# A change to a kernel

A Trainium2 kernel in raw Bass. Each change is traced through the code before it is run; then its result is given, and at the end why.

## The kernel

This version passes the check below. Parts that the changes do not touch are left out, as marked.

~~~python
from contextlib import ExitStack
import concourse.bass as bass
from concourse import mybir
F32 = mybir.dt.float32
F32R = mybir.dt.float32r
U32 = mybir.dt.uint32
I32 = mybir.dt.int32
ACT = mybir.ActivationFunctionType
ALU = mybir.AluOpType
AX = mybir.AxisListType
P = 128
B, T, D = 2, 2048, 256
KD = D // P
TS = 512
NS = T // TS
NJ = TS // P
# ... lines 17 to 25 left out
NCT = DI // P
NR = 4
MLP_W = 2 * KD * P + D
MP_IN, MP_OUT = 2 * KD * P, D
MP_VEC = MP_IN + MP_OUT
MP_CS = MP_VEC + 8
# ... lines 32 to 43 left out
def mm3(pe, out, w, x, first=True, last=True):
# ... lines 45 to 48 left out
class Phase:
# ... lines 50 to 55 left out
    def clear(self):
        first = self.pool[0].num
# ... lines 58 to 63 left out
    act.activation(out, x, ACT.Ln, bias=eps).then_inc(ph[name + "_ln"], 1)
    need(act, ph, **{name + "_ln": 1})
    act.activation(out, out, ACT.Exp, scale=-0.5).then_inc(ph[name], 1)
def program(nc, xT, table, gla_w, gla_wo, wbc, moe0, ffn0, moe1, mamba, a_dram, outT):
    ctx = ExitStack()
    with ctx:
        pool = [ctx.enter_context(nc.semaphore(f"sig{i}")) for i in range(118)]
        assert [s.num for s in pool] == list(range(pool[0].num, pool[0].num + len(pool)))
        def sb(name, shape, dt=F32, where=ctx):
            return where.enter_context(nc.sbuf_tensor(name, shape, dt))
        bank = ctx.enter_context(nc.psum_tensor("bank", [P, 8, TS], F32))
        tab = sb("tab", [P, TABLE_W])
        def col(name):
            a, b = _cols[name]
            return tab[:, a:b]
# ... lines 79 to 91 left out
        ea_drams = tuple(nc.dram_tensor(f"ea_scratch{b}", (HM, T), F32, kind="Internal").ap() for b in range(B))
# ... lines 93 to 123 left out
def places(dve, p, n0, E, NG, one, pick, comb, ranks, sums, tmp, past, numbers, count, found, base, out):
# ... lines 125 to 132 left out
    blocks, upto_b, first, starts, parts = (count[:, i] for i in range(5))
# ... lines 134 to 178 left out
def layer0(nc, pool, bank, xT, gla_w, gla_wo, ffn0, m_dram, ffn_dram, wi_dram, wo_dram, acc_dram, moe0, rows_dram,
           sorted_dram, disp, swdge, col, colk):
    G = B * NS
# ... lines 182 to 185 left out
    MLP, RF = MLP_W, 3
    with ExitStack() as own:
        def sb(name, shape, dt=F32):
            return own.enter_context(nc.sbuf_tensor("l0_" + name, shape, dt))
        w_hi, w_lo = sb("gw_hi", [P, KD, 768], F32R), sb("gw_lo", [P, KD, 768], F32R)
        wo_hi, wo_lo = sb("gwo_hi", [P, KD, D], F32R), sb("gwo_lo", [P, KD, D], F32R)
        state = sb("state", [P, 2, D])
# ... lines 193 to 195 left out
        ph = Phase(nc, pool)
# ... lines 197 to 241 left out
        x_tok = xo[:].rearrange("p k t -> p (k t)").rearrange("p (j d) -> p j d", d=D)
# ... lines 243 to 248 left out
        s_raw, s_out = sb("s_raw", [P, MP_CS]), sb("s_out", [P, 2 * MLP], F32R)
        ph = Phase(nc, pool)
# ... lines 251 to 253 left out
        def done(eng, name, g, per=1):
            if g >= 0:
                eng.wait_ge(ph[name], (g + 1) * per)
        def has(g):
            return 0 <= g < G
# ... lines 259 to 277 left out
        BEATS = range(-1, G + 2)
        with nc.Block(no_gpsimd_drain=True) as block:
            @block.sync
            def _(sp):
# ... lines 282 to 317 left out
                for k in BEATS:
                    a, c, f = k, k - 1, k - 2
                    fetch(split_of(k, 0))
                    if has(k - 3):
                        bb, ts = at(k - 3)
# ... lines 323 to 331 left out
                    if has(a + 1) and a >= 0:
                        bb, ts = at(a + 1)
# ... lines 334 to 352 left out
                bb, ts = at(G - 1)
# ... lines 354 to 575 left out
            def _(act):
# ... lines 577 to 600 left out
                def high(n):
# ... lines 602 to 606 left out
                    act.activation(s_out[:, 0:w], s_raw[:, 0:w], ACT.Copy).then_inc(ph["high"], 1)
                def tanh_gate(f, t):
# ... lines 609 to 611 left out
                    act.activation(su[:, n % 2], bank[:, 4, :], ACT.Tanh, scale=0.5).then_inc(ph["th"], 1)
                def hidden_high(f, t):
# ... lines 614 to 616 left out
                    act.activation(u_hi[:, n % 2], su[:, n % 2], ACT.Copy).then_inc(ph["u_hi"], 1)
                def high_part(out, src):
                    return act.activation(out, src, ACT.Copy)
                for k in BEATS:
                    a, c, f = k, k - 1, k - 2
                    if has(a):
# ... lines 623 to 625 left out
                        act.activation(lowrank, bank[0:LR, 4, :], ACT.Copy).then_inc(ph["rank"], 1)
# ... lines 627 to 629 left out
                        act.activation(rt["gate"][:], lg[:, :, E0:2 * E0], ACT.Tanh, scale=0.5).then_inc(ph["rgate"], 1)
                    high(split_of(k, 0))
                    if has(a):
# ... lines 633 to 636 left out
                        act.activation(g_l[:], bank[:, 4, :], ACT.Abs, bias=col("gk_b")).then_inc(ph["absz"], 1)
                        done(act, "absz", a)
                        act.activation(g_l[:], g_l[:], ACT.Exp, scale=-1.0).then_inc(ph["e1"], 1)
                        done(act, "xt", a)
                        done(act, "yms", a - 2)
                        act.activation(xo[:].rearrange("p k t -> p (k t)"),
                                       bank[:, 4:6, :].rearrange("p j d -> p (j d)"), ACT.Copy).then_inc(ph["x_tok"], 1)
                        done(act, "v_ps", a)
                        done(act, "o_ps", (a - 2) * NC0 + NC0 - 1)
                        act.activation(v[:, a % 2].rearrange("p j d -> p (j d)"),
                                       bank[:, 4:6, :].rearrange("p j d -> p (j d)"), ACT.Copy).then_inc(ph["v"], 1)
# ... lines 648 to 653 left out
                    if has(a):
                        done(act, "gate_ps", a)
                        done(act, "og", a - 2)
                        act.activation(sgate[:, a % 2], bank[:, 4:6, :], ACT.Tanh, scale=0.5).then_inc(ph["tgate"], 1)
                    if has(f):
                        tanh_gate(f, 0)
                    if has(c):
                        done(act, "hms", c)
                        act.activation(hs[:], bank[:, 6:8, :], ACT.Ln, bias=col("eps6")).then_inc(ph["hr_ln"], 1)
                    if has(a):
                        done(act, "e1", a)
                        act.activation(g_l[:], g_l[:], ACT.Ln, bias=1.0).then_inc(ph["l1"], 1)
                    if has(c):
                        exp_of(hs[:], "hr", c)
                    if has(a):
# ... lines 669 to 671 left out
                        act.activation(eb[:], cum[:], ACT.Exp, scale=1.0 / GNORM).then_inc(ph["eb"], 1)
# ... lines 673 to 680 left out
                    if has(a):
                        done(act, "ke", a - 1)
                        act.activation(enb[:], cum[:], ACT.Exp, scale=-1.0 / GNORM).then_inc(ph["enb"], 1)
                        done(act, "rest", a)
                        act.activation(rest[:], rest[:], ACT.Exp, scale=1.0 / GNORM).then_inc(ph["el"], 1)
# ... lines 686 to 721 left out
            def _(pl):
                def masked(c, n):
# ... lines 724 to 726 left out
                    pl.tensor_tensor(qb[:, n % 4], qe[:, n * CH:(n + 1) * CH].unsqueeze(1).broadcast_to([P, H0, CH]),
                                     col("headmask").unsqueeze(2).broadcast_to([P, H0, CH]), ALU.mult).then_inc(ph["qb"], 1)
# ... lines 729 to 745 left out
                def low(n):
# ... lines 747 to 752 left out
                    pl.tensor_tensor(s_out[:, w:2 * w], s_raw[:, 0:w], s_out[:, 0:w].bitcast(F32), ALU.subtract).then_inc(ph["low"], 1)
# ... lines 754 to 783 left out
            def _(dve):
                def advance(c, n):
# ... lines 786 to 788 left out
                    if n == NC0 - 1 and c % NS == NS - 1:
                        dve.memset(state[:, (n + 1) % 2], 0.0).then_inc(ph["state"], 1)
                    else:
                        dve.scalar_tensor_tensor(state[:, (n + 1) % 2], state[:, n % 2],
                                                 eb[:, (n + 1) * CH - 1:(n + 1) * CH], um[:, n % 2],
                                                 ALU.mult, ALU.add).then_inc(ph["state"], 1)
                def core(c, j):
# ... lines 796 to 799 left out
                    dve.tensor_tensor(am[:], bank[:, 6, :].rearrange("p (h c) -> p h c", h=H0),
                                      col("causal64").unsqueeze(1).broadcast_to([P, H0, CH]), ALU.mult).then_inc(ph["am"], 1)
# ... lines 802 to 833 left out
                def wide(t):
                    return t.broadcast_to([P, NJ, E0])
# ... lines 836 to 851 left out
                def choose(a):
# ... lines 853 to 860 left out
                    dve.tensor_tensor(rt["bi"][:, :, 0:E0], rt["pr"][:, :, 0:E0],
                                      col("bias0").unsqueeze(1).broadcast_to([P, NJ, E0]), ALU.add).then_inc(ph["biased"], 1)
                    dve.tensor_tensor(rt["sh"][:, :, 0:E0], rt["pr"][:, :, 0:E0],
                                      col("scale0").unsqueeze(1).broadcast_to([P, NJ, E0]), ALU.mult).then_inc(ph["scaled"], 1)
# ... lines 865 to 873 left out
                    io = col("iota")[:, 0:E0].unsqueeze(1).broadcast_to([P, NJ, E0])
                    js = slice(a * NJ, (a + 1) * NJ)
# ... lines 876 to 906 left out
                def decay_sum(a):
# ... lines 908 to 917 left out
                    dve.tensor_tensor(rest[:].rearrange("p (c t) -> p c t", c=NC0),
                                      c3[:, :, CH - 1:CH].broadcast_to([P, NC0, CH]), c3, ALU.subtract).then_inc(ph["rest"], 1)
                def out_norm(c):
                    done(dve, "hr", c)
                    done(dve, "yms", c - 1)
# ... lines 923 to 955 left out
                def attention_sum(c):
# ... lines 957 to 960 left out
                    dve.tensor_tensor(base[:, c % 3], bank[:, 0:2, :], base[:, c % 3], ALU.add).then_inc(ph["acc"], 1)
# ... lines 962 to 964 left out
                def scale_out(n):
                    if n is None or n < NT - 1:
                        return
                    if n == NT - 1:
                        done(dve, "low", n - 1)
                        dve.memset(s_raw[:], 0.0).then_inc(ph["s_zero"], 1)
# ... lines 971 to 977 stand in the diff
                    scale_out(split_of(k, 0))
                    if has(c):
                        core(c, 1)
# ... lines 981 to 1025 left out
                    if has(f):
                        done(dve, "down", f * NT + NT - 1)
                        dve.tensor_tensor(base[:, f % 3], bank[:, 6:8, :], base[:, f % 3], ALU.add).then_inc(ph["evac"], 1)
# ... lines 1029 to 1037 left out
def experts(nc, pool, bank, moe0, sorted_dram, out_dram, disp, col):
# ... lines 1039 to 1041 left out
    with ExitStack() as own:
        def sb(name, shape, dt=F32, where=own):
            return where.enter_context(nc.sbuf_tensor("ex_" + name, shape, dt))
        gu_hi, gu_lo = sb("gu_hi", [P, E0, KD, GU], F32R), sb("gu_lo", [P, E0, KD, GU], F32R)
        wd_hi, wd_lo = sb("wd_hi", [HH, E0, 2, D], F32R), sb("wd_lo", [HH, E0, 2, D], F32R)
        RG = 4
        with ExitStack() as setup:
            raw = sb("raw", [P, RG, 2 * KD * P], F32, setup)
# ... lines 1050 to 1053 left out
            def tile_of(i, k):
                return raw[:, i % RG, 2 * k * P:2 * (k + 1) * P].rearrange("p (m c) -> p m c", m=2)[:, :, 0:E0 * Q]\
                    .rearrange("p m (e f) -> p m e f", e=E0)
            with nc.Block(no_gpsimd_drain=True) as block:
                @block.sync
                def _(sp):
                    for i in range(NI):
                        if i >= RG:
                            sp.wait_ge(ph["low"], 2 * (i - RG + 1))
                        sp.dma_start(raw[:, i % RG, :], moe0[i, :, 0:2 * KD * P]).then_inc(ph[f"raw{i % RG}"], 16)
# ... lines 1064 to 1068 left out
                def _(act):
                    for i in range(NI):
                        act.wait_ge(ph[f"raw{i % RG}"], (i // RG + 1) * 16)
                        for k in range(KD):
                            act.activation(columns(gu_hi, i, k), tile_of(i, k), ACT.Copy).then_inc(ph["high"], 1)
                        if i % NI2 == NI2 - 1:
                            h = i // NI2
                            act.wait_ge(ph[f"down{h}"], NI2 * 16)
                            act.activation(wd_hi[:, :, h, :], wd_raw[:, :, h, :], ACT.Copy).then_inc(ph["down_high"], 1)
# ... lines 1078 to 1089 left out
        with ExitStack() as blocks:
# ... lines 1091 to 1096 left out
            XT, UG, HT, OUT = 0, 2, 4, 6
            ph = Phase(nc, pool)
            def done(eng, name, n):
                if n >= 0:
                    eng.wait_ge(ph[name], n + 1)
            def has(n):
                return 0 <= n < NB
            def rows(n):
                return slice(n * P, (n + 1) * P)
            BEATS = range(-2, NB + 3)
            with nc.Block(no_gpsimd_drain=True) as block:
# ... lines 1108 to 1125 left out
                def _(pe):
                    expert = {}
                    def turn(n):
                        pe.wait_ge(ph[f"x{n % RX}"], (n // RX + 1) * 16)
                        done(pe, "x_lo", n - 2)
                        for k in range(KD):
                            i = pe.transpose(bank[:, XT + n % 2, k * P:(k + 1) * P], x[:, n % RX, k * P:(k + 1) * P], col("ident"))
# ... lines 1133 to 1178 left out
                def _(act):
# ... lines 1180 to 1184 left out
                    def tanh(n):
                        done(act, "gu", n)
                        done(act, "gated", n - 2)
                        act.activation(th[:, n % 2], bank[:, UG + n % 2, 0:IN0], ACT.Tanh, scale=0.5).then_inc(ph["th"], 1)
# ... lines 1189 to 1193 left out
                    def out(n):
# ... lines 1195 to 1197 left out
                        act.activation(y[:, n % RO], bank[:, OUT + n % 2, 0:D], ACT.Copy).then_inc(ph["y"], 1)
# ... lines 1199 to 1233 left out
def front(nc, pool, bank, wbc, acc_dram, rows_out, sorted_dram, f_dram, a_drams, ea_drams, dec_dram, disp, disp1, swdge,
          st, x_all, col, colk):
    G = B * NS
    NG = NS * NJ
    with ExitStack() as own:
        def sb(name, shape, dt=F32):
            return own.enter_context(nc.sbuf_tensor("fr_" + name, shape, dt))
# ... lines 1241 to 1243 left out
        ph = Phase(nc, pool)
        with nc.sbuf_tensor("fr_bc_raw", [P, KD, D], F32) as w_raw, nc.Block(no_gpsimd_drain=True) as block:
            @block.sync
            def _(sp):
                sp.dma_start(w_raw[:], wbc).then_inc(ph["raw"], 16)
                sp.wait_ge(ph["raw"], 16)
# ... lines 1250 to 1263 left out
        RA = 3
        acc = sb("acc", [P, RA, KD, TS])
# ... lines 1266 to 1279 left out
        ph = Phase(nc, pool)
        def done(eng, name, g, per=1):
            if g >= 0:
                eng.wait_ge(ph[name], (g + 1) * per)
        def has(g):
            return 0 <= g < G
# ... lines 1286 to 1295 left out
        BEATS = range(G + 2)
        SCATTER = {NS + 2: (0, 5), NS + 3: (5, 10), NS + 4: (10, NG)}
        with nc.Block(no_gpsimd_drain=True) as block:
            @block.sync
            def _(sp):
                def fetch(g):
                    bb, ts = at(g)
                    if g >= RA:
                        sp.wait_ge(ph[f"kept{g % RA}"], g // RA * 16)
                    sp.dma_start(acc[:, g % RA], acc_dram[bb, :, :, ts]).then_inc(ph[f"acc{g % RA}"], 16)
                fetch(0)
                n = sorted_dram.shape[0] // 4
                for i in range(4):
                    sp.dma_start(sorted_dram[i * n:(i + 1) * n].rearrange("(p r) d -> p r d", p=P),
                                 zeros[:].unsqueeze(1).broadcast_to([P, n // P, D])).then_inc(ph["cleared"], 16)
                for k in BEATS:
# ... lines 1312 to 1314 left out
                    if has(c):
                        bb, ts = at(c)
                        done(sp, "base", c)
                        sp.dma_start(acc_dram[bb, :, :, ts], acc[:, c % RA]).then_inc(ph[f"kept{c % RA}"], 16)
# ... lines 1319 to 1322 left out
                        sp.dma_start(a_drams[bb][:, ts], a_log).then_inc(ph["a_out"], 16)
                        sp.dma_start(ea_drams[bb][:, ts], absz).then_inc(ph["a_out"], 16)
# ... lines 1325 to 1526 left out
            def _(dve):
                for k in BEATS:
# ... lines 1529 to 1591 left out
                    if has(c):
# ... lines 1593 to 1602 left out
                        dve.tensor_tensor(dt, lnu, d, ALU.add).then_inc(ph["sp"], 1)
# ... lines 1604 to 1622 left out
                        dve.tensor_tensor(rest.rearrange("p (j t) -> p j t", j=NJ),
                                          a3[:, :, P - 1:P].broadcast_to([HM, NJ, P]), a3, ALU.subtract).then_inc(ph["rest"], 1)
                        done(dve, "cb_ps", c)
                        dve.tensor_tensor(st["cb"][:, js, :], bank[:, 4, :].rearrange("p (j t) -> p j t", j=NJ),
                                          col("causal128").unsqueeze(1).broadcast_to([P, NJ, P]), ALU.mult).then_inc(ph["cb"], 1)
# ... lines 1628 to 1640 left out
def experts1(nc, pool, bank, moe1, sorted_dram, rows_out, acc_dram, disp1, swdge, x_all, col):
    G = B * NS
    NI = moe1.shape[0]
    GU, HH, Q = 2 * IN1, IN1, 8
    N = B * NB1
    NG = NS * NJ
    with ExitStack() as own:
        def sb(name, shape, dt=F32, where=own):
            return where.enter_context(nc.sbuf_tensor("ey_" + name, shape, dt))
        gu_hi, gu_lo = sb("gu_hi", [P, NE, KD, GU], F32R), sb("gu_lo", [P, NE, KD, GU], F32R)
        wd_hi, wd_lo = sb("wd_hi", [HH, NE, D], F32R), sb("wd_lo", [HH, NE, D], F32R)
        RG = 4
        with ExitStack() as setup:
            raw = sb("raw", [P, RG, 2 * KD * P], F32, setup)
# ... lines 1655 to 1660 left out
            with nc.Block(no_gpsimd_drain=True) as block:
                @block.sync
                def _(sp):
                    for i in range(NI):
                        if i >= RG:
                            sp.wait_ge(ph["low"], 2 * (i - RG + 1))
                        sp.dma_start(raw[:, i % RG, :], moe1[i, :, 0:2 * KD * P]).then_inc(ph[f"raw{i % RG}"], 16)
# ... lines 1668 to 1670 left out
                def _(act):
                    for i in range(NI):
                        act.wait_ge(ph[f"raw{i % RG}"], (i // RG + 1) * 16)
                        for k in range(KD):
                            act.activation(columns(gu_hi, i, k), tile_of(i, k), ACT.Copy).then_inc(ph["high"], 1)
                    act.wait_ge(ph["down"], NI * 16)
                    act.activation(wd_hi[:], wd_raw[:], ACT.Copy).then_inc(ph["down_high"], 1)
# ... lines 1678 to 1693 left out
        acc = sb("acc", [P, 2, KD, TS])
        ring = x_all[:, 0:4 * NJ, :].rearrange("p (a j c) d -> p a j c d", a=2, c=2)
        z = x_all[:, 4 * NJ:5 * NJ, :]
        IN, UG, HT, OUT, SUM = 0, 2, 4, 5, 6
        ph = Phase(nc, pool)
        def done(eng, name, n, per=1):
            if n >= 0:
                eng.wait_ge(ph[name], (n + 1) * per)
        def has(n):
            return 0 <= n < N
# ... lines 1704 to 1708 left out
        BEATS = range(-2, N + 3)
# ... lines 1710 to 1712 left out
        with nc.Block(no_gpsimd_drain=True) as block:
            @block.sync
            def _(sp):
                def fetch(g):
                    bb, ts = at(g)
                    if g >= 2:
                        sp.wait_ge(ph[f"kept{g % 2}"], g // 2 * 16)
                    sp.dma_start(acc[:, g % 2], acc_dram[bb, :, :, ts]).then_inc(ph[f"acc{g % 2}"], 16)
                def keep(g):
                    bb, ts = at(g)
                    done(sp, "sum", g)
                    sp.dma_start(acc_dram[bb, :, :, ts], acc[:, g % 2]).then_inc(ph[f"kept{g % 2}"], 16)
# ... lines 1725 to 1749 left out
            def _(pe):
# ... lines 1751 to 1773 left out
                def down(n):
# ... lines 1775 to 1777 left out
                    o = bank[:, OUT, 0:D]
# ... lines 1779 to 1783 left out
                def rows_turned(g):
                    done(pe, "sum", g - 1)
# ... lines 1786 to 1790 left out
                for k in BEATS:
# ... lines 1792 to 1809 left out
            def _(act):
                def high(n):
                    done(act, "xt", n)
                    done(act, "gu", n - 2)
                    act.activation(x_hi[:, n % 2].rearrange("p k t -> p (k t)"), bank[:, IN + n % 2, 0:D], ACT.Copy)\
                        .then_inc(ph["x_hi"], 1)
                def tanh(n):
                    done(act, "gu", n)
                    done(act, "gated", n - 2)
                    act.activation(th[:, n % 2], bank[:, UG + n % 2, 0:HH], ACT.Tanh, scale=0.5).then_inc(ph["th"], 1)
                def hidden_high(n):
                    done(act, "ht", n)
                    done(act, "out", n - 2)
                    act.activation(h_hi[:, n % 2], bank[0:HH, HT, 0:P], ACT.Copy, scale=0.5).then_inc(ph["h_hi"], 1)
                def out(n):
# ... lines 1825 to 1827 left out
                    act.activation(y[:, n % RO], bank[:, OUT, 0:D], ACT.Copy).then_inc(ph["y"], 1)
                def first(g):
                    done(act, "turned", g - 1)
                    for j in range(NJ):
                        n = g * NJ + j
                        act.wait_ge(swdge[f"back{g % 2}{j}"], (g // 2 + 1) * 32)
                        act.activation(z[:, j], ring[:, g % 2, j, 0, :], ACT.Copy, scale=disp1["weight"][:, 0, n:n + 1])\
                            .then_inc(ph["first"], 1)
                for k in BEATS:
# ... lines 1837 to 1844 left out
                    if slice_of(k) is not None:
                        first(slice_of(k))
                for g in range(NS, G):
                    first(g)
# ... lines 1849 to 1869 left out
            def _(dve):
# ... lines 1871 to 1885 left out
                def second(g):
                    for j in range(NJ):
                        n = g * NJ + j
                        done(dve, "first", n)
                        dve.scalar_tensor_tensor(z[:, j], ring[:, g % 2, j, 1, :], disp1["weight"][:, 1, n:n + 1], z[:, j],
                                                 ALU.mult, ALU.add).then_inc(ph["z"], 1)
                def add(g):
                    dve.wait_ge(ph[f"acc{g % 2}"], (g // 2 + 1) * 16)
                    done(dve, "turned", g)
                    dve.tensor_tensor(acc[:, g % 2], bank[:, SUM:SUM + KD, :], acc[:, g % 2], ALU.add).then_inc(ph["sum"], 1)
                for k in BEATS:
# ... lines 1897 to 1918 left out
def ssm(nc, pool, bank, m_dram, wi_dram, wo_dram, a_drams, ea_drams, dec_dram, acc_dram, f_dram, outT, st, col):
    with ExitStack() as own:
        def sb(name, shape, dt=F32):
            return own.enter_context(nc.sbuf_tensor(name, shape, dt))
        b_tok, c_feat, cb, a_tok, w_tok = (st[n] for n in ("b_tok", "c_feat", "cb", "a_tok", "w_tok"))
        G = B * NS
        N, R, HALF = G * NCT, 3, NCT // 2
        wi = sb("wi", [P, R, 2 * MP_IN], F32R)
        wo = sb("wo", [P, R, MP_OUT])
        a_wide = sb("a_wide", [P, R, 2, TS])
        ea = sb("ea", [P, R, TS])
# ... lines 1930 to 1936 stand in the diff
        cv, tz = sb("cv", [P, TS]), sb("tz", [P, TS])
        xs = sb("xs", [P, 2, TS])
        zs = sb("zs", [P, NS, TS])
        x_tok, xd = sb("x_tok", [P, NJ, P]), sb("xd", [P, NJ, P])
        mt, mm = sb("mt", [P, 2, TS]), sb("mm", [P, 2, TS])
# ... lines 1942 to 1948 stand in the diff
        X, Z, XT, INTRA, INTER, UPD, OUT = 1, 0, 2, 3, 4, 5, 6
        ph = Phase(nc, pool)
        def done(eng, name, g, per=1):
            if g >= 0:
                eng.wait_ge(ph[name], (g + 1) * per)
        def landed(eng, name, g, per=16):
            eng.wait_ge(ph[f"{name}{g % R}"], (g // R + 1) * per)
        def has(g):
            return 0 <= g < N
        def step(s):
            return slice(s % NS * TS, (s % NS + 1) * TS)
        def chunk(j):
# ... lines 1961 to 1967 stand in the diff
            def _(sp):
                def weights_in(g):
                    done(sp, "zp", g - R)
# ... lines 1971 to 1976 left out
                def since_start(g):
                    done(sp, "t1", g - R)
                    t, s = g % NCT, g // NCT
                    for h in range(2):
                        src = ea_drams[s // NS][2 * t + h:2 * t + h + 1, step(s)].rearrange("o t -> (o t)")
                        sp.dma_start(ea[h * PH:(h + 1) * PH, g % R], src.partition_broadcast(PH)).then_inc(ph[f"ea{g % R}"], 16)
# ... lines 1983 to 1989 left out
                def decays(s):
                    done(sp, "state", (s - 1) * NCT - 1, NJ)
                    sp.dma_start(dec[:, s % 2], dec_dram[s * HM * NJ:(s + 1) * HM * NJ].partition_broadcast(P))                        .then_inc(ph[f"dec{s % 2}"], 16)
                def sums(s):
# ... lines 1994 to 2000 stand in the diff
                    done(sp, "inter", (NS - 1) * NCT - 1)
                    sp.dma_start(chain[:, 0], m_dram[:, :, MP_ST:MP_W].rearrange("t p c -> p t c")).then_inc(ph["init"], 16)
                inputs(0)
                weights_in(0)
                sp.dma_start(vec[:], m_dram[:, :, MP_VEC:MP_ST].rearrange("t p c -> p t c")).then_inc(ph["vec"], 16)
# ... lines 2006 to 2008 left out
                for k in range(-1, N + 1):
# ... lines 2010 to 2014 left out
                    if has(k - 1):
                        weights_out(k - 1)
                    s, t = k // NCT, k % NCT
# ... lines 2018 to 2026 stand in the diff
                keep(G - 1)
                done(sp, "kept", G - 1, 16)
            @block.tensor
            def _(pe):
                def project(g, dst, m, name):
# ... lines 2032 to 2034 left out
                    for k in range(KD):
                        a = (2 * k + m) * P
                        i = mm3(pe, bank[:, dst, :], (wi[:, g % R, a:a + P], wi[:, g % R, MP_IN + a:MP_IN + a + P]),
                                (f[:, s % 2, 0, k, :], f[:, s % 2, 1, k, :]), k == 0, k == KD - 1)
                    i.then_inc(ph[name], 1)
                def scores(g):
                    done(pe, "mm", g)
                    done(pe, "x_tok", g)
                    done(pe, "t2", g - 1)
                    for j in range(NJ):
                        for h in range(2):
                            i = pe.matmul(bank[h * PH:(h + 1) * PH, INTRA, chunk(j)], x_tok[:, j, h * PH:(h + 1) * PH],
                                          mm[:, h, chunk(j)], start=True, stop=True)
                    i.then_inc(ph["intra"], 1)
# ... lines 2049 to 2054 stand in the diff
                    i.then_inc(ph["u"], 1)
                def from_state(g):
                    done(pe, "state", g, NJ)
                    done(pe, "t1", g - 1)
                    for j in range(NJ):
                        a = g // NCT * TS + j * P
                        i = pe.matmul(bank[:, INTER, chunk(j)], before(g, j), c_feat[:, a:a + P], start=True, stop=True)
                    i.then_inc(ph["inter"], 1)
                def project_out(g):
                    t, s = g % NCT, g // NCT
# ... lines 2065 to 2086 stand in the diff
                for k in BEATS:
                    if has(k):
# ... lines 2089 to 2094 stand in the diff
                        scores(k - 1)
                        update(k - 1)
                    if k - 2 in (0, NS * NCT):
# ... lines 2098 to 2106 stand in the diff
                        turn(k)
            @block.scalar
            def _(act):
                def convolve(g):
                    s, t = g // NCT, g % NCT
                    done(act, "xp", g)
                    act.wait_ge(ph["edge"], 2 * s + (t >= HALF) + 1)
                    if s < G - 1:
                        act.activation(halo[:, t, :], bank[:, X, TS - 3:TS], ACT.Copy).then_inc(ph["halo"], 1)
                    done(act, "xs", g - 1)
                    act.activation(cv[:], bank[:, X, :], ACT.Identity, bias=taps[:, t, 4:5], scale=taps[:, t, 3:4])\
                        .then_inc(ph["c0"], 1)
                def gate(g):
                    done(act, "zp", g)
                    done(act, "zs", g - 1)
                    act.activation(tz[:], bank[:, Z, :], ACT.Tanh, scale=0.5).then_inc(ph["tz"], 1)
                def differences(g, h):
# ... lines 2124 to 2127 left out
                    for j in range(NJ):
                        i = act.activation(mt[:, h, chunk(j)], a_wide[:, g % R, h, chunk(j)], ACT.Relu,
                                           bias=a_tok[:, s * NJ + j, 2 * t + h:2 * t + h + 1], scale=-1.0)
                    if h:
                        i.then_inc(ph["arg"], 1)
                def tanh(g):
                    done(act, "tap", g, NR)
                    done(act, "x_tok", g - 1)
                    act.activation(bank[:, XT, :], cv[:], ACT.Tanh).then_inc(ph["th"], 1)
                def square(g):
                    done(act, "y", g)
                    done(act, "y2", g - 1)
                    act.activation(ys[:], y[:], ACT.Square).then_inc(ph["ys"], 1)
                def decays(g):
                    done(act, "arg", g)
                    act.activation(mt[:], mt[:], ACT.Exp, scale=-1.0).then_inc(ph["ex"], 1)
                def tokens(g):
                    done(act, "xt", g)
# ... lines 2146 to 2163 stand in the diff
                    if has(k - 3):
# ... lines 2165 to 2174 stand in the diff
            def _(pl):
                def decayed(g):
                    s = g // NCT
                    done(pl, "ex", g)
                    done(pl, "intra", g - 1)
                    pl.tensor_tensor(mm[:], mt[:], cb[:, s * NJ:(s + 1) * NJ, :].rearrange("p j t -> p (j t)")
                                     .unsqueeze(1).broadcast_to([P, 2, TS]), ALU.mult).then_inc(ph["mm"], 1)
                def to_end(g):
                    s, t = g // NCT, g % NCT
                    done(pl, "x_tok", g)
                    done(pl, "u", g - 1)
                    pl.tensor_tensor(xd[:].rearrange("p j (h c) -> p j h c", h=2),
                                     x_tok[:].rearrange("p j (h c) -> p j h c", h=2),
                                     w_tok[:, s * NJ:(s + 1) * NJ, 2 * t:2 * t + 2].unsqueeze(3)
                                     .broadcast_to([P, NJ, 2, PH]), ALU.mult).then_inc(ph["xd"], 1)
                def outputs(g):
                    done(pl, "t2", g)
                    done(pl, "t1", g)
                    done(pl, "ys", g - 1)
# ... lines 2194 to 2197 left out
                    done(pl, "out", g - 2)
                    pl.tensor_tensor(yz[:, g % 2], y[:], zs[:, g % NS], ALU.mult).then_inc(ph["yz"], 1)
                def squares(g):
                    s, t = g // NCT, g % NCT
# ... lines 2202 to 2211 stand in the diff
                        to_end(k - 1)
                    if has(k - 3):
                        outputs(k - 3)
# ... lines 2215 to 2242 stand in the diff
                        a = NR - 1 - k
                        dve.scalar_tensor_tensor(cv[:, a:TS], bank[:, X, 0:TS - a], taps[:, t, k:k + 1], cv[:, a:TS],
                                                 ALU.mult, ALU.add).then_inc(ph["tap"], 1)
                def gate(g):
# ... lines 2247 to 2249 left out
                def silu(g):
                    done(dve, "th", g)
                    done(dve, "t2", g - 2)
                    dve.scalar_tensor_tensor(xs[:, g % 2], bank[:, XT, :], 1.0, cv[:], ALU.add, ALU.mult).then_inc(ph["xs"], 1)
                def scan(g):
# ... lines 2255 to 2259 left out
                    if g >= NCT:
                        done(dve, "state", g - NCT, NJ)
                    if g == NS * NCT:
                        dve.wait_ge(ph["init"], 32)
                    for j in range(NJ):
                        if j:
                            dve.wait_ge(ph["state"], g * NJ + j)
                        after = part[:, g % 2, j, :] if j < NJ - 1 else chain[:, (s + 1) % 2, t, :]
                        if j == NJ - 1 and s % NS == NS - 1:
                            dve.sem_inc(ph["state"], 1)
                            break
                        for h in range(2):
                            hs = slice(h * PH, (h + 1) * PH)
                            d = (2 * t + h) * NJ + j
                            i = dve.scalar_tensor_tensor(after[:, hs], before(g, j)[:, hs], dec[:, s % 2, d:d + 1],
                                                         bank[:, UPD, j * P + h * PH:j * P + (h + 1) * PH], ALU.mult, ALU.add)
                        i.then_inc(ph["state"], 1)
                def own_tokens(g):
                    done(dve, "intra", g)
                    done(dve, "y", g - 2)
                    dve.scalar_tensor_tensor(t2[:, g % 2], xs[:, g % 2], vec[:, g % NCT, 5:6], bank[:, INTRA, :],
                                             ALU.mult, ALU.add).then_inc(ph["t2"], 1)
                def state_part(g):
                    done(dve, "inter", g)
# ... lines 2284 to 2322 stand in the diff
    import concourse.bacc as bacc
    from concourse.bass_utils import run_bass_kernel_spmd as run
    w = {n: np.asarray(a) for n, a in inputs.items()}
# ... lines 2326 to 2339 left out
    put("mean_di", np.full((P, P), 1.0 / DI))
    put("scan64", np.broadcast_to(f % CH != 0, (P, TS)))
    put("scan128", np.broadcast_to(f % P != 0, (P, TS)))
# ... lines 2343 to 2346 left out
    put("iota", np.broadcast_to(f[:, :NE], (P, NE)))
    put("bias0", np.broadcast_to(w["L0_ffn_extra_bias"], (P, E0)))
    put("scale0", np.broadcast_to(w["L0_ffn_extra_scale"], (P, E0)))
# ... lines 2350 to 2353 left out
    put("eps5", np.full((P, 1), 1e-5))
# ... lines 2355 to 2406 left out
~~~

## The check

Each version is built for the chip and then run in the instruction-level simulator with its race detector on. The run must end, and the outputs must be finite and agree with the reference within bounds. A version can fail by a data race, a semaphore race, a deadlock, NaN or inf, wrong values, a read of memory that it has not written, or a refusal by the build. The simulator fills memory that was never written with NaN and refuses most reads of bytes that still belong to an earlier tile.

## Change 1, to the kernel above

~~~diff
--- before.py
+++ after.py
@@ -971,7 +971,7 @@
                         return
                     split_in(dve, n)
                     split_kept(dve, n - 1)
-                    dve.tensor_scalar(s_out[:, 2 * MP_IN:2 * MP_IN + MP_OUT], s_raw[:, MP_IN:MP_VEC],
+                    dve.tensor_scalar(s_out[:, 2 * MP_IN:2 * MP_IN + MP_OUT].bitcast(F32), s_raw[:, MP_IN:MP_VEC],
                                       s_raw[:, MP_VEC + 6:MP_VEC + 7], 0.5, ALU.mult, ALU.mult).then_inc(ph["s_wo"], 1)
                 for k in BEATS:
                     a, c, f = k, k - 1, k - 2
@@ -1930,7 +1930,7 @@
         dec = sb("dec", [P, 2, HM * NJ])
         vec = sb("vec", [P, NCT, 12])
         taps = sb("taps", [P, NCT, 5])
-        halo, edge = sb("halo", [P, NCT, 3]), sb("edge", [P, NCT, 3])
+        halo, first = sb("halo", [P, NCT, 3]), sb("edge", [P, NCT, 3])
         edge1, edge2 = sb("edge1", [P, NCT, 2]), sb("edge2", [P, NCT, 1])
         chain = sb("chain", [P, 2, NCT, P])
         part = sb("part", [P, 2, NJ - 1, P])
@@ -1942,7 +1942,8 @@
         t1, t2 = sb("t1", [P, TS]), sb("t2", [P, 2, TS])
         y, ys = sb("y", [P, TS]), sb("ys", [P, TS])
         yz = sb("yz", [P, 2, TS])
-        y2, yr = sb("y2", [P, TS]), sb("yr", [P, TS])
+        y2, yr = sb("y2", [P, 2, TS]), sb("yr", [P, TS])
+        PIECE = TS // 2
         proj = sb("proj", [P, KD, TS])
         f = sb("f", [P, 2, 2, KD, TS], F32R)
         acc = sb("acc", [P, KD, TS])
@@ -1961,7 +1962,7 @@
             return slice(j * P, (j + 1) * P)
         def before(g, j):
             return part[:, g % 2, j - 1, :] if j else chain[:, (g // NCT) % 2, g % NCT, :]
-        BEATS = range(N + 6)
+        BEATS = range(N + 7)
         LAST = NCT - 1
         with nc.Block(no_gpsimd_drain=True) as block:
             @block.sync
@@ -1994,7 +1995,7 @@
                     done(sp, "kept", s - 1, 16)
                     sp.dma_start(acc[:], acc_dram[s // NS, :, :, step(s)]).then_inc(ph["acc"], 16)
                 def keep(s):
-                    done(sp, "sum", s)
+                    done(sp, "sum", s, 4)
                     sp.dma_start(outT[s // NS, :, :, step(s)], acc[:]).then_inc(ph["kept"], 16)
                 def start():
                     done(sp, "state", (NS - 1) * NCT - 1, NJ)
@@ -2018,9 +2019,9 @@
                     if t == 4 and s + 1 < G:
                         inputs(s + 1)
                         decays(s + 1)
-                    if t == 8 and 0 < s:
+                    if t == 15 and 0 < s:
                         keep(s - 1)
-                    if t == 8 and has(k):
+                    if t == 15 and has(k):
                         sums(s)
                     if k == (NS - 1) * NCT + 4:
                         start()
@@ -2049,6 +2050,8 @@
                 def update(g):
                     done(pe, "xd", g)
                     done(pe, "state", g - 1, NJ)
+                    if g % NCT >= 3:
+                        done(pe, "yr_ln", g // NCT - 1)
                     for j in range(NJ):
                         i = pe.matmul(bank[:, UPD, chunk(j)], b_tok[:, g // NCT * NJ + j, :], xd[:, j, :],
                                       start=True, stop=True)
@@ -2065,22 +2068,20 @@
                     done(pe, "yz", g)
                     landed(pe, "wo", g)
                     if t == 0:
-                        done(pe, "evac", s - 1)
+                        done(pe, "raw", s - 1)
                     for m in range(KD):
                         i = pe.matmul(bank[:, OUT + m, :], wo[:, g % R, m * P:(m + 1) * P], yz[:, g % 2],
                                       start=t == 0, stop=t == LAST)
                     i.then_inc(ph["out"], 1)
                 def mean_square(s):
+                    g = min(s * NCT + LAST + 3, N - 1)
                     done(pe, "y2", s * NCT + LAST)
-                    done(pe, "x_tok", min(s * NCT + LAST + 3, N - 1))
-                    done(pe, "xs", min(s * NCT + LAST + 4, N - 1))
-                    pe.matmul(bank[:, XT, :], col("mean_di"), y2[:], start=True, stop=True).then_inc(ph["yms"], 1)
+                    done(pe, "u", g)
+                    done(pe, "state", g, NJ)
+                    pe.matmul(bank[:, UPD, :], col("mean_di"), y2[:, s % 2], start=True, stop=True).then_inc(ph["yms"], 1)
                 def turn(g):
                     done(pe, "xs", g)
                     done(pe, "x_tok", g - 1)
-                    s, t = g // NCT, g % NCT
-                    if t >= 3:
-                        done(pe, "yr_ln", s - 1)
                     for j in range(NJ):
                         i = pe.transpose(bank[:, XT, chunk(j)], xs[:, g % 2, chunk(j)], col("ident"))
                     i.then_inc(ph["xt"], 1)
@@ -2089,6 +2090,10 @@
                         landed(pe, "wi", k)
                         done(pe, "tap", k - 1, NR)
                         project(k, X, 1, "xp")
+                    e = k - 5
+                    if has(e) and e % NCT == LAST:
+                        mean_square(e // NCT)
+                    if has(k):
                         done(pe, "zs", k - 1)
                         project(k, Z, 0, "zp")
                     if has(k - 1):
@@ -2098,9 +2103,6 @@
                         pe.wait_ge(ph["init"], 16 * (k // (NS * NCT) + 1))
                     if has(k - 2):
                         from_state(k - 2)
-                    e = k - 4
-                    if has(e) and e % NCT == LAST:
-                        mean_square(e // NCT)
                     if has(k - 4):
                         project_out(k - 4)
                     if has(k):
@@ -2146,18 +2148,28 @@
                     done(act, "intra", g - 1)
                     done(act, "xd", g - 1)
                     act.activation(x_tok[:].rearrange("p j c -> p (j c)"), bank[:, XT, :], ACT.Copy).then_inc(ph["x_tok"], 1)
+                def evacuate(s):
+                    done(act, "out", s * NCT + LAST)
+                    done(act, "sum", s - 1, 4)
+                    act.activation(proj[:], bank[:, OUT:OUT + KD, :], ACT.Copy).then_inc(ph["raw"], 1)
                 def inverse_norm(s):
                     done(act, "yms", s)
-                    done(act, "evac", s - 1)
-                    act.activation(yr[:], bank[:, XT, :], ACT.Ln, bias=col("eps5")).then_inc(ph["yr_ln"], 1)
+                    done(act, "evac", s - 1, 4)
+                    act.activation(yr[:], bank[:, UPD, :], ACT.Ln, bias=col("eps5")).then_inc(ph["yr_ln"], 1)
                     done(act, "yr_ln", s)
                     act.activation(yr[:], yr[:], ACT.Exp, scale=-0.5).then_inc(ph["yr"], 1)
                 act.wait_ge(ph["vec"], 16)
                 act.activation(taps[:], vec[:, :, 0:5], ACT.Copy, scale=0.5).then_inc(ph["taps"], 1)
                 act.wait_ge(ph["taps"], 1)
                 for k in BEATS:
+                    e = k - 5
+                    if has(e) and e % NCT == LAST:
+                        evacuate(e // NCT)
                     if has(k):
                         convolve(k)
+                    if has(e) and e % NCT == LAST:
+                        inverse_norm(e // NCT)
+                    if has(k):
                         gate(k)
                         differences(k, 0)
                         tanh(k)
@@ -2165,10 +2177,6 @@
                         square(k - 3)
                     if has(k):
                         differences(k, 1)
-                    e = k - 4
-                    if has(e) and e % NCT == LAST:
-                        inverse_norm(e // NCT)
-                    if has(k):
                         decays(k)
                         tokens(k)
             @block.gpsimd
@@ -2202,10 +2210,10 @@
                     done(pl, "ys", g)
                     done(pl, "y2", g - 1)
                     if t == 0:
-                        done(pl, "yms", s - 1)
-                        pl.tensor_copy(y2[:], ys[:]).then_inc(ph["y2"], 1)
+                        done(pl, "yms", s - 2)
+                        pl.tensor_copy(y2[:, s % 2], ys[:]).then_inc(ph["y2"], 1)
                     else:
-                        pl.tensor_tensor(y2[:], y2[:], ys[:], ALU.add).then_inc(ph["y2"], 1)
+                        pl.tensor_tensor(y2[:, s % 2], y2[:, s % 2], ys[:], ALU.add).then_inc(ph["y2"], 1)
                 for k in BEATS:
                     if has(k - 1):
                         decayed(k - 1)
@@ -2215,28 +2223,28 @@
                         squares(k - 3)
             @block.vector
             def _(dve):
-                def edges(s, half):
+                def edge(s, half, i):
                     ts = slice(half * HALF, (half + 1) * HALF)
                     n = 5 * (2 * s + half)
                     src = halo[:, ts, :] if s % NS else vec[:, ts, 8:11]
-                    if s % NS:
-                        done(dve, "halo", (s - 1) * NCT + half * HALF + HALF - 1)
                     def tap(k, width):
                         return taps[:, ts, k:k + 1].broadcast_to([P, HALF, width])
-                    dve.tensor_tensor(edge[:, ts, :], src, tap(0, 3), ALU.mult).then_inc(ph["edge_op"], 1)
-                    dve.tensor_tensor(edge1[:, ts, :], src[:, :, 1:3], tap(1, 2), ALU.mult).then_inc(ph["edge_op"], 1)
-                    dve.tensor_tensor(edge2[:, ts, :], src[:, :, 2:3], tap(2, 1), ALU.mult).then_inc(ph["edge_op"], 1)
-                    dve.wait_ge(ph["edge_op"], n + 3)
-                    dve.tensor_tensor(edge[:, ts, 0:2], edge[:, ts, 0:2], edge1[:, ts, :], ALU.add).then_inc(ph["edge_op"], 1)
-                    dve.wait_ge(ph["edge_op"], n + 4)
-                    i = dve.tensor_tensor(edge[:, ts, 0:1], edge[:, ts, 0:1], edge2[:, ts, :], ALU.add)
-                    i.then_inc(ph["edge_op"], 1)
-                    dve.wait_ge(ph["edge_op"], n + 5)
-                    dve.sem_inc(ph["edge"], 1)
+                    if i == 0 and s % NS:
+                        done(dve, "halo", (s - 1) * NCT + half * HALF + HALF - 1)
+                    if i < 3:
+                        o = (first, edge1, edge2)[i]
+                        dve.tensor_tensor(o[:, ts, :], src[:, :, i:3], tap(i, 3 - i), ALU.mult).then_inc(ph["edge_op"], 1)
+                    if i == 3:
+                        dve.wait_ge(ph["edge_op"], n + 3)
+                        dve.tensor_tensor(first[:, ts, 0:2], first[:, ts, 0:2], edge1[:, ts, :], ALU.add).then_inc(ph["edge_op"], 1)
+                    if i == 4:
+                        dve.wait_ge(ph["edge_op"], n + 4)
+                        dve.tensor_tensor(first[:, ts, 0:1], first[:, ts, 0:1], edge2[:, ts, :], ALU.add).then_inc(ph["edge"], 1)
+                        dve.sem_inc(ph["edge_op"], 1)
                 def convolve(g):
                     t = g % NCT
                     done(dve, "c0", g)
-                    dve.tensor_tensor(cv[:, 0:3], cv[:, 0:3], edge[:, t, :], ALU.add).then_inc(ph["tap"], 1)
+                    dve.tensor_tensor(cv[:, 0:3], cv[:, 0:3], first[:, t, :], ALU.add).then_inc(ph["tap"], 1)
                     for k in range(NR - 1):
                         if k:
                             dve.wait_ge(ph["tap"], g * NR + k + 1)
@@ -2284,39 +2292,41 @@
                     landed(dve, "ea", g, 32)
                     done(dve, "y", g - 1)
                     dve.tensor_tensor(t1[:], bank[:, INTER, :], ea[:, g % R], ALU.mult).then_inc(ph["t1"], 1)
-                def evacuate(s):
-                    done(dve, "out", s * NCT + LAST)
+                def scale(s, i):
+                    m, ts = i // 2, slice(i % 2 * PIECE, (i % 2 + 1) * PIECE)
+                    done(dve, "raw", s)
                     done(dve, "yr", s)
-                    dve.tensor_tensor(proj[:], bank[:, OUT:OUT + KD, :], yr[:].unsqueeze(1).broadcast_to([P, KD, TS]), ALU.mult)\
-                        .then_inc(ph["evac"], 1)
-                def add(s):
-                    done(dve, "evac", s)
+                    dve.tensor_tensor(proj[:, m, ts], proj[:, m, ts], yr[:, ts], ALU.mult).then_inc(ph["evac"], 1)
+                def add(s, i):
+                    m, ts = i // 2, slice(i % 2 * PIECE, (i % 2 + 1) * PIECE)
+                    dve.wait_ge(ph["evac"], 4 * s + i + 1)
                     done(dve, "acc", s, 16)
-                    dve.tensor_tensor(acc[:], acc[:], proj[:], ALU.add).then_inc(ph["sum"], 1)
+                    dve.tensor_tensor(acc[:, m, ts], acc[:, m, ts], proj[:, m, ts], ALU.add).then_inc(ph["sum"], 1)
                 dve.wait_ge(ph["taps"], 1)
-                edges(0, 0)
-                edges(0, 1)
+                for i in range(10):
+                    edge(0, i // 5, i % 5)
                 dve.wait_ge(ph["init"], 16)
                 for k in BEATS:
-                    e = k - 5
-                    if has(e) and e % NCT == LAST:
-                        evacuate(e // NCT)
                     if has(k):
                         convolve(k)
                         gate(k)
                         silu(k)
                     s, t = k // NCT, k % NCT
-                    if t == HALF + 1 and s + 1 < G:
-                        edges(s + 1, 0)
-                    if t == 1 and 0 < s < G:
-                        edges(s, 1)
+                    if 0 <= t - HALF - 1 < 5 and s + 1 < G:
+                        edge(s + 1, 0, t - HALF - 1)
+                    if 0 <= t - 1 < 5 and 0 < s < G:
+                        edge(s, 1, t - 1)
                     if has(k - 1):
                         scan(k - 1)
                         own_tokens(k - 1)
                     if has(k - 2):
                         state_part(k - 2)
-                    if has(e) and e % NCT == LAST:
-                        add(e // NCT)
+                    if s and 6 <= t < 14 and s < G:
+                        (add if t % 2 else scale)(s - 1, (t - 6) // 2)
+                for i in range(4):
+                    scale(G - 1, i)
+                for i in range(4):
+                    add(G - 1, i)
         ph.clear()
 def kernel(**inputs):
     import numpy as np
~~~

### Trace

1. Hunks in order.
   - layer0 `scale_out`: the write to `s_out[:, 2*MP_IN:...]` gains `.bitcast(F32)`.
   - ssm buffers: tensor `edge` becomes `first`. `y2` becomes [P, 2, TS]. `PIECE` = 256.
   - BEATS: N+6 becomes N+7.
   - sync: `keep` waits `sum` times 4. `keep` and `sums` move from t == 8 to t == 15.
   - tensor: `update` waits `yr_ln`. `project_out` waits `raw`. `mean_square` writes UPD (bank 5) instead of XT (bank 2) and moves to e = k-5. `turn` loses its `yr_ln` wait.
   - scalar: new `evacuate` (banks 6 and 7 to `proj`, semaphore `raw`). `inverse_norm` reads UPD and moves.
   - gpsimd: `squares` uses `y2[:, s % 2]` and waits `yms` s-2.
   - vector: `edges` is split into five-step `edge`. `evacuate`/`add` become four `scale` and four `add` pieces.

2. layer0. Is the F32 view legal? `s_out` is F32R, 4 bytes, and `low` already reads `s_out[:, 0:w].bitcast(F32)`. The written bytes and the `s_wo` increment stay the same. In ssm `wo` is F32, and `project_out` multiplies it with `yz`, also F32. The outgoing DMA is among the left-out lines. Unrounded weights can only be closer to the reference.

3. Constants. t == 8 was reached in the passing code, and t == 15 must be reached now. The definition of DI is left out. NCT as 24 (DI = 3072) fits `t == 4`, `t == 8` and HALF+1, so HALF = 12, G = 8, N = 192. `y2` grows by 2 KiB. The visible ssm tensors come to about 136 KiB and the `st` tensors to roughly 60 KiB. The table width is not printed, so no total can be formed.

4. Sync queue. At k = -1, t = 23 and s = -1: `0 < s` is false and `has(-1)` is false. At k = 15, `sums(0)` loads `acc`. At k = 39, `keep(0)` waits `sum` >= 4, then `sums(1)` waits `kept` >= 16. Vector adds slice 0 at beats 31, 33, 35 and 37, so four increments arrive by beat 37.
   Could sync, stopped at k = 39, starve beat 37? Its own fetches for beats up to 38 precede, and the loop starts at -1. At k = 39 `weights_out(38)` comes earlier still in the beat. At k = 183, `keep(6)` needs `sum` 28, reached at beat 181, and `sums(7)` follows. `keep(7)` after the loop needs 32, which the four tail `add` calls give. No starvation follows from the printed lines.

5. PSUM bank 5, the riskiest reuse, with s = 0. At PE beat 28, `project(28, X)` is followed by `mean_square(0)` with g = 26. It waits `y2` 23 (gpsimd beat 26), `u` 26 (PE beat 27) and `state` 26 x NJ (vector beat 27), so `scan(26)` has finished reading UPD. It writes all 512 columns with start and stop.
   `update(27)` comes later in the same beat. 27 % 24 = 3, so it waits `yr_ln` 0, posted by the Ln that reads bank 5. `scan(27)` can only use data after `u` 27. Updates 24 to 26 precede `mean_square` on beats 25 to 27. Every later update of that slice has g % 24 >= 3.
   The PSUM page of the Trainium skill makes any two engines on one bank and quadrant collide. Here PE, ACT and DVE accesses to bank 5 are chained by `state`, `yms`, `yr_ln` and `u`.

6. Does that chain deadlock? ACT beat 28: `evacuate(0)` waits `out` 23 (PE beat 27), `convolve(28)` waits `xp` 28, and `inverse_norm(0)` waits `yms` 0. PE issues `xp` 28, then `yms`, then waits `zs` 27, which belongs to vector beat 27. `state` 26 needs `u` 26, which needs `xd` 26, from gpsimd beat 27 on `x_tok` 26. `y2` 23 needs ACT's `square(23)` at beat 26. None needs ACT past `convolve(28)`. PE then reaches `update(27)` after `scores(27)`, whose `mm` 27 needs `ex` 27 from ACT beat 27. There is no cycle.

7. XT without the old wait. `turn` waits `xs` g and `x_tok` g-1, and ACT's tanh waits `x_tok` g-1. The mean square is out of this bank, so dropping `yr_ln` leaves only the tanh, silu, transpose and copy chain, which those semaphores order.

8. Banks 6 and 7 and `proj`. `evacuate(0)` reads after `out` 23. `project_out(24)` at beat 28 has t = 0 and waits `raw` 0, so the new group starts after the copy. `evacuate(1)` waits `sum` >= 4, hence all scales and adds of slice 0 are done with `proj`. `scale` waits `raw` and `yr`. `inverse_norm(1)` waits `evac` >= 4 before overwriting `yr`.

9. Pieces on vector. t = 6 gives `scale` i = 0, t = 7 `add` i = 0, and so on to t = 13 `add` i = 3. The `add` waits `evac` >= 4s+i+1, exactly the increments issued so far. For i = 0..3, m = 0,0,1,1 with columns 0:256 and 256:512, covering KD x TS once. The tail runs four scales, then four adds, each with its own wait. The last slice: ACT and PE reach e = 191 at k = 196, within range(199). `mean_square(7)` uses g = min(194, 191) = 191, so `state` 768 is asked for and `scan(191)` gives it, the last by `sem_inc`.

10. `y2`. `squares(48)` waits `yms` 0 before overwriting slot 0. `squares(24)` at beat 27 writes slot 1 while slot 0 may still be read at beat 28. Each later square waits `y2` g-1.

11. Split `edge`. Order of groups: (0,0), (0,1), (1,0) at beats 13 to 17, (1,1) at beats 25 to 29. With n = 5(2s+half), group (1,0) has n = 10. i = 3 waits 13 with 13 issued, and i = 4 waits 14 with 14 issued, then `sem_inc` makes 15. No wait can be met by an increment of a different group.
   The old wait for n+5 before posting `edge` is gone: does `convolve` read `first` stale? The Vector page says program order does not make a same-engine read after write safe. Here the i = 4 instruction itself posts `edge` on completion, ACT waits `edge` >= 2s+(t>=12)+1 before `c0`, and vector waits `c0` before reading `first`. That round trip orders it.

12. `halo`. Group (s,1) reads columns 12:24 at t = 1..3 after waiting `halo` (s-1)*24+23. ACT overwrites column 12 at t = 12 only after `edge` >= 2s+2, which implies i = 0..2 finished through the n+3 wait. Group (s+1,0) waits `halo` s*24+11 at beat t = 13, and ACT rewrites columns 0:12 only in slice s+1 after `edge` 2s+3. Overwriting `first[:, 0:12]` at t = 13 follows `convolve(11)`, whose taps were waited for. Both deadlines (17 before 24, 29 before 36) hold.

13. Names. `edges` has no printed call left; `first` replaces the tensor at every printed use. `raw` is one new semaphore out of 118, and the visible ssm names number about sixty. Operands: ACT reads PSUM and writes SBUF, gpsimd touches only SBUF, and the in-place vector pieces are SBUF.

14. Weighing: no printed line yields a fault. The riskiest new access is the mean square in bank 5 between two updates. It is closed by `done(pe, "state", g, NJ)` before it and `done(pe, "yr_ln", g // NCT - 1)` after it. Residual doubt lies in SBUF space and the left-out sync lines. The forecast is a pass.

Verdict before the run: it passes the check (chance of passing: 87 in 100).

### Result

The version passed the check.

## Why change 1 passed

A near version failed with a data race:

~~~text
PsumBankConflict: PSUM bank conflict (core 0): PE WRITE(bank) and the earlier Activation READ(bank) both use PSUM bank 5, partitions 0-31, and nothing orders them: the earlier instruction is Activation instruction #1831 and engine PE is only synchronized with Activation instructions through #1827.
Prior Instruction I-37961 : ACT Activation wait:S[sig40]>=1 out=[dt.float32@yr_set:[[512, 128], [1, 512]]] in=[dt.float32@bank_set+2560:[[4096, 128], [1, 512]], dt.float32@tab_set+2043:[[2392, 128], [1, 1]], 1, 0] func=ActivationFunctionType.Ln  update:S[sig42]++1
[cut]
~~~

From that version to this one:

~~~diff
--- before.py
+++ after.py
@@ -2051,5 +2051,5 @@
                     done(pe, "xd", g)
                     done(pe, "state", g - 1, NJ)
-                    if g % NCT >= 4:
+                    if g % NCT >= 3:
                         done(pe, "yr_ln", g // NCT - 1)
                     for j in range(NJ):
~~~

The change moves the mean square from bank 2 (`XT`) into bank 5 (`UPD`): `mean_square` writes `bank[:, UPD, :]`, `inverse_norm` reads it, and `update` writes the same bank. At PE beat 28 `mean_square(0)` is issued, then `update(27)` in the same beat. Everything else `update(27)` waits for (`xd` 27, `state` 26, and `mm` 27 through `scores(27)`) rests on ACT work of beat 27, which stands before the Ln.

The one order is `if g % NCT >= 3: done(pe, "yr_ln", g // NCT - 1)`. With NCT 24, 27 % 24 = 3, so the limit must be 3. `done(pe, "state", g, NJ)` with g = 26 guards the other side, the scan's read before the mean square.

The near version has 4. Its message names the Ln that waits `S[sig40]>=1` and reads `bank_set+2560`, which is 5 x 512: `inverse_norm(0)` after `yms`. PE is synchronised only through #1827, and the Ln is #1831. The PE instruction is cut off, but the two versions differ only for an `update` with g % NCT = 3, so it is a matmul of `update(27)`. The rule comes from the message and the PSUM page: two engines on one bank and quadrant need an order.

The trace in hindsight. Step 5 decided it: it worked out g = 26 for the mean square, found `update(27)` later in the same beat and closed it with "27 % 24 = 3, so it waits `yr_ln` 0", the very line the near version weakens. Step 6 rightly shows that this wait closes no cycle.

Step 13 is false in "the visible ssm names number about sixty": the printed ssm lines give 50, still below 118.

Step 3's NCT, and its 60 KiB for the `st` tensors, rest on left-out lines, as do step 4's "own fetches for beats up to 38". The pass settles the doubts over space and the sync queue for the build and the simulator; a chip was not run.

To carry over. When a PSUM result moves into a bank that another loop stage also writes, find by loop index the first write issued after it, and check that the guard's threshold makes exactly that write wait for the other engine's read.
